# A change to a kernel

A Trainium2 kernel in raw Bass. Each change is traced through the code before it is run; then its result is given, and at the end why.

## The inputs

The reference program's inputs, by name, type and shape:

~~~text
L0_attn_x: float32 [8, 1024, 256]
L0_attn_phase: float32 [4, 256]
L0_attn_Wq: float32 [256, 1024]
L0_attn_bq: float32 [1024]
L0_attn_Wk: float32 [256, 1024]
L0_attn_bk: float32 [1024]
L0_attn_Wv: float32 [256, 1024]
L0_attn_bv: float32 [1024]
L0_attn_Wo: float32 [1024, 256]
L0_attn_bo: float32 [256]
L0_ffn_router_w: float32 [8, 256]
L0_ffn_router_b: float32 [8]
L0_ffn_temperature: float32 [1]
L0_ffn_wg: float32 [8, 256, 512]
L0_ffn_wp: float32 [8, 256, 512]
L0_ffn_wo: float32 [8, 512, 256]
~~~

## The kernel

This version passes the check below. Parts that the changes do not touch are left out, as marked.

~~~python
from contextlib import ExitStack
import concourse.bass as bass
from concourse import mybir
F32 = mybir.dt.float32
F32R = mybir.dt.float32r
BF16 = mybir.dt.bfloat16
I32 = mybir.dt.int32
ALU = mybir.AluOpType
ACT = mybir.ActivationFunctionType
AX = mybir.AxisListType
NB, S, D, H = 8, 1024, 256, 4
E, F = 8, 512
N = NB * S
NT = N // 128
NQ = NT // 4
NM = 2 * NT + E - 1
ITERS = 3
QE = 4
class Chain:
    def __init__(self, eng, sem):
        self.eng, self.sem, self.n = eng, sem, 0
    def __call__(self, ins):
        self.n += 1
        ins.then_inc(self.sem, 1)
        self.eng.wait_ge(self.sem, self.n)
def program(nc, x, phase, Wq, bq, Wk, bk, Wv, bv, Wo, bo, rw, rb, temp, wg, wp, wo, out):
    ctx = ExitStack()
    def sb(name, shape, dt=F32):
        return ctx.enter_context(nc.sbuf_tensor(name, shape, dt))
    def sem(name):
        return ctx.enter_context(nc.semaphore(name))
    with ctx:
        xf = x.rearrange("b s d -> (b s) d")
        of = out.rearrange("b s d -> (b s) d")
        xn_d = nc.dram_tensor("xn_d", [N, D], F32).ap()
        s_d = nc.dram_tensor("s_d", [N, D], F32).ap()
        u_d = nc.dram_tensor("u_d", [N, H * D], F32).ap()
        y_d = nc.dram_tensor("y_d", [2 * N + NM * 128, D], F32).ap()
# ... lines 39 to 45 stand in the diff
        AUX = sb("AUX", [128, 8192])
        Wv_s = AUX[:, 0:2048].rearrange("p (k n) -> p k n", k=2)
        WvT = AUX[:, 2048:4096].rearrange("p (c n) -> p c n", c=8)
        Wo_s = AUX[:, 4096:6144].rearrange("p (c n) -> p c n", c=8)
        bvT = AUX[:, 6144:6152]
        c4 = AUX[0:4, 6160:7184]
        big = [AUX[:, 512 * i:512 * i + 512] for i in range(12)]
        em = AUX[:, 6144:6144 + NM * 7]
# ... lines 54 to 60 stand in the diff
        XL = sb("XL", [128, 2, 512], F32R)
        XTJ = sb("XTJ", [128, 2, 4, 128])
        UN = sb("UN", [128, 3, 512])
        US = sb("US", [128, 2, 4, D])
        TM = sb("TM", [128, 512])
        AB = sb("AB", [128, 2, 512])
        AT = sb("AT", [128, 2, 128])
        RO = sb("RO", [128, 2, D])
# ... lines 69 to 73 left out
        YS = AUX[:, 2560:3072].rearrange("p (a d) -> p a d", a=2)
        toks = AUX[:, 3072:3072 + 2 * NM].bitcast(I32).rearrange("p (m o) -> p m o", o=2)
        gidx = AUX[:, 3072 + 2 * NM:3072 + 3 * NM].bitcast(I32)
        cY1, cY2, cN, cX, cS = (AUX[:, 3072 + 1024 * i:4096 + 1024 * i].rearrange("p (i d) -> p i d", d=D)
                                for i in range(5))
# ... lines 79 to 85 stand in the diff
        pht = sb("pht", [128, 8])
        php = sb("php", [128, 4, 8])
        trig = sb("trig", [128, 2, 8])
        bqk = sb("bqk", [128, 2, 8])
        bcs = sb("bcs", [128, 2, 2, 8])
        rstd = sb("rstd", [128, NT])
        l1 = big[11][:, 0:NT].bitcast(I32)
        l2 = big[11][:, NT:2 * NT].bitcast(I32)
        src = big[11][:, 2 * NT:6 * NT].bitcast(I32).rearrange("p (n k o) -> p n k o", k=2, o=2)
        Wst = ((US[:, 0, :, :].rearrange("p c d -> p (c d)"), US[:, 1, :, :].rearrange("p c d -> p (c d)")),
               (XB[:, :, :].rearrange("p i d -> p (i d)"), XTJ[:, :, :, :].rearrange("p k j r -> p (k j r)")))
        tok0 = UN[:, 2, 0:2 * NM].bitcast(I32).rearrange("p (m o) -> p m o", o=2)
        eoff = sb("eoff", [128, NM], I32)
        iom_i = eoff
        iom = big[10][:, 0:NM]
        ioe_i = sb("ioe_i", [128, E], I32)
        ioe = sb("ioe", [128, E])
        rwT = sb("rwT", [128, 2, E])
        rb_b = sb("rb_b", [128, E])
        tmp_b = sb("tmp_b", [128, 2])
        eps = sb("eps", [128, 1])
        i8 = sb("i8", [128, 2, E], I32)
        SS = sb("SS", [128, 2, 16])
# ... lines 109 to 117 stand in the diff
        RT = AB
        ps = [ctx.enter_context(nc.psum_tensor(f"ps{i}", [128, 512], F32)) for i in range(8)]
        RING = ps[0:3]
        pXT, pS, pR, pM = ps[3], ps[4:6], ps[6], ps[7]
        bT, bH, bP, bG = ps[4:8]
        mG, mP, mX, mH, mY = ps[0:2], ps[2:4], ps[4], ps[5], ps[6:8]
        s_wv, s_wo, s_qk, s_ph, s_sm = (sem(n) for n in ("s_wv", "s_wo", "s_qk", "s_ph", "s_sm"))
        s_x = [sem(f"s_x{i}") for i in range(NQ)]
        s_const = sem("s_const")
        s_io = sem("s_io")
# ... lines 128 to 134 stand in the diff
        s_sv, s_sa, s_sp = sem("s_sv"), sem("s_sa"), sem("s_sp")
        s_disp, s_eoff = sem("s_disp"), sem("s_eoff")
        s_z, s_sc, s_tl = sem("s_z"), sem("s_sc"), sem("s_tl")
        s_wgl, s_wol = sem("s_wgl"), sem("s_wol")
        s_xb, s_xt, s_xtc, s_xtd = sem("s_xb"), sem("s_xt"), sem("s_xtc"), sem("s_xtd")
        s_ch, s_ca, s_cd = sem("s_ch"), sem("s_ca"), sem("s_cd")
        s_s, s_sm1, s_sub, s_exp, s_ab, s_r2, s_atc, s_mx, s_ro = (
            sem(n) for n in ("s_s", "s_sm1", "s_sub", "s_exp", "s_ab", "s_r2", "s_atc", "s_mx", "s_ro"))
        s_uw = [sem(f"s_uw{i}") for i in range(3)]
        s_us = [sem("s_us0"), sem("s_us1")]
        s_rs = [sem("s_rs0"), sem("s_rs1")]
        s_g = [sem("s_g0"), sem("s_g1")]
        s_gt, s_gtc, s_u, s_gr, s_h, s_ht, s_htc, s_dn, s_ye = (
            sem(n) for n in ("s_gt", "s_gtc", "s_u", "s_gr", "s_h", "s_ht", "s_htc", "s_dn", "s_ye"))
# ... lines 149 to 154 stand in the diff
        for k in range(2, QE):
# ... lines 156 to 165 stand in the diff
            return ap[512 * q:512 * q + 512, :].rearrange("(i p) d -> p i d", p=128)
# ... lines 167 to 172 stand in the diff
        def _(e):
            e.dma_start(Wv_s, Wv.rearrange("(k p) n -> p k n", p=128)).then_inc(s_wv, 16)
            e.dma_start(Wo_s, Wo.rearrange("(c p) n -> p c n", p=128)).then_inc(s_wo, 16)
            for q in range(NQ):
                e.dma_start(X[:, 4 * q:4 * q + 4, :], blk(xf, q)).then_inc(s_x[q], 16)
# ... lines 178 to 196 stand in the diff
                j = c // 2
                e.wait_ge(s_ca, 24 * q + 16 + c + 1)
                e.dma_start(u_out[q, j, :, 512 * (c % 2):512 * (c % 2) + 512], UN[:, w % 3, :]).then_inc(s_uw[w % 3], 16)
            def load_u(n):
                w = 8 * (n // 4) + 8
                for i in range(3):
                    e.wait_ge(s_uw[i], 16 * ((w - i + 2) // 3))
                if n >= 2:
# ... lines 205 to 294 stand in the diff
            ch(e.memset(ident[:, :], 0.0))
            e.affine_select(out=ident[:, :], in_=ident[:, :], compare_op=ALU.not_equal, fill=1.0,
                            base=0, pattern=[[-1, 128]], channel_multiplier=1).then_inc(s_const, 1)
# ... lines 298 to 304 stand in the diff
            ch(e.memset(tok0, 0))
            e.iota(tok0[:, :, 0], [[1, NM]], base=2 * N, channel_multiplier=NM)
            e.drain().then_inc(s_io, 1)
            e.wait_ge(s_io, 1)
            e.dma_start(tok_d.rearrange("(p m) o -> p (m o)", p=128),
# ... lines 310 to 316 stand in the diff
            def xtj(q):
                e.wait_ge(s_xtd, 2 * q + 2)
                if q:
                    e.wait_ge(s_ch, 24 * q)
                for k in range(2):
                    e.tensor_tensor(XTJ[:, k, :, :],
                                    XH[:, k, :].bitcast(F32).rearrange("p (r j) -> p j r", j=4),
                                    XL[:, k, :].bitcast(F32).rearrange("p (r j) -> p j r", j=4),
                                    ALU.add).then_inc(s_xtj, 1)
# ... lines 326 to 328 left out
            for n in range(NT):
                if n in (4, 26):
                    xtj(n // 20 + 2)
                for k, l in enumerate((l1, l2)):
                    e.indirect_dma_start(tok_d, bass.IndirectOffsetOnAxis(l[:, n:n + 1], 0),
                                         src[:, n, k, :], None).then_inc(s_sc, 16)
            e.wait_ge(s_sc, 16 * 2 * NT)
            e.wait_ge(s_eoff, 1)
# ... lines 337 to 343 stand in the diff
                        e.wait_ge(s_gt, m - 1)
                    e.indirect_dma_start(XG[:, m % 2, :], None, xn_d,
                                         bass.IndirectOffsetOnAxis(gidx[:, m:m + 1], 0)).then_inc(s_g[m % 2], 16)
                if m >= 5:
                    e.wait_ge(s_ye, m - 4)
                    e.indirect_dma_start(y_d, bass.IndirectOffsetOnAxis(toks[:, m - 5, 0:1], 0),
                                         YS[:, (m - 5) % 2, :], None).then_inc(s_y[(m - 5) % 2], 16)
            def total(q):
                e.wait_ge(s_cl, 16 * loads[q])
                ch(e.tensor_tensor(cY1, cY1, cY2, ALU.add))
                e.tensor_tensor(cY1, cY1, cN, ALU.add).then_inc(s_ct, 1)
            for q in range(QE, NQ + 1):
                if q > QE:
                    total(q - 1)
                if q < NQ:
# ... lines 359 to 362 left out
                elif q < 2 * QE - 1:
                    total(q - QE + 1)
        @block.scalar
        def _(e):
# ... lines 367 to 384 left out
            for i in range(16):
# ... lines 386 to 388 left out
                    e.activation(tA[:, :], tA[:, :], ACT.Sqrt, bias=eps[:, 0:1]).then_inc(s_sd, 1)
                e.wait_ge(s_m, i + 1)
                e.activation(M_s[:, k, :].rearrange("p (j g o) -> p j g o", j=4, g=4)[:, 2 * jp:2 * jp + 2, g, :],
                             ps[i % 3][:, :].rearrange("p (j o) -> p j o", j=2), ACT.Copy).then_inc(s_mc, 1)
# ... lines 393 to 411 stand in the diff
                    e.wait_ge(s_r, i - 1)
                e.activation(RT[:, i % 2, 0:512], (bT, bH)[i % 2][:, :], ACT.Copy).then_inc(s_rtc, 1)
            sc, t, ex = big[0], big[1], big[2]
            side = {}
# ... lines 416 to 430 left out
            def silu(q):
                e.wait_ge(s_ct, order[q] + 1)
                e.activation(cY2, cY1, ACT.Silu).then_inc(s_cg, 1)
# ... lines 434 to 444 left out
            def segment(q0, q1):
                xt(q0, 0)
                xt(q0, 1)
                for q in range(q0, q1):
                    for c in range(24):
                        e.wait_ge(s_ch, 24 * q + c + 1)
                        b = RING[(24 * q + c) % 3][:, :]
                        if c < 16:
                            x, i = c // 8, c % 8
                            e.activation(QT[:, 2 * x, i % 2, :].rearrange("p (t h) -> p t h", h=H)[:, :, i // 2], b,
                                         ACT.Identity, bias=bcs[:, x, 0, i:i + 1],
                                         scale=trig[:, 0, i:i + 1]).then_inc(s_ca, 1)
                        else:
                            w = 8 * q + c - 16
                            if w >= 3:
                                e.wait_ge(s_uw[w % 3], 16 * (w // 3))
                            e.activation(UN[:, w % 3, :], b, ACT.Copy).then_inc(s_ca, 1)
                        if 24 * q + c in side:
                            side[24 * q + c]()
                        if (q, c) in silus:
                            silu(silus[q, c])
                        if q > q0 and q != 1 and c in (2, 5, 8, 11):
                            turned(4 * q - 4 + c // 3)
                        if q + 1 < q1 and c in (17, 20):
                            xt(q + 1, c // 20)
                    for i in range(4):
                        n = 4 * q + i
                        if q == 1:
# ... lines 473 to 478 stand in the diff
                    turned(4 * q1 - 4 + i)
            e.wait_ge(s_trig, 1)
            e.wait_ge(s_z, 16)
            segment(0, QE)
# ... lines 483 to 514 left out
            segment(QE, NQ)
        @block.tensor
        def _(e):
# ... lines 518 to 531 left out
            for i in range(16):
                k, g, jp = i // 8, i // 2 % 4, i % 2
                if i >= 3:
                    e.wait_ge(s_mc, i - 2)
# ... lines 536 to 540 left out
            for jp in range(2):
                e.wait_ge(s_mc, 14 + jp)
# ... lines 543 to 546 left out
            def rt(i):
# ... lines 548 to 550 left out
                for n in range(2):
                    for k in range(2):
                        mm = e.transpose((bT, bH)[i % 2][:, 256 * n + 128 * k:256 * n + 128 * k + 128],
                                         X[:, 2 * i + n, 128 * k:128 * k + 128], ident[:, :])
# ... lines 555 to 563 left out
            for i in range(NT // 2):
# ... lines 565 to 567 left out
            rmm(NT // 2 - 1)
            e.wait_ge(s_const, 3)
            side = {}
            def sink(it, k):
# ... lines 572 to 574 left out
                elif k == 1:
# ... lines 576 to 583 left out
            for it in range(ITERS):
                for k in range(3):
                    side[13 * it + (5, 7, 11)[k]] = lambda it=it, k=k: sink(it, k)
            side[13 * ITERS + 6] = sink_end
# ... lines 588 to 594 stand in the diff
                    mm = e.transpose(pXT[:, 128 * i:128 * i + 128], XB[:, i, 128 * k:128 * k + 128], ident[:, :])
                mm.then_inc(s_xt, 1)
            def ring(n):
                if n >= 3:
# ... lines 599 to 612 left out
            def turn(n):
                e.wait_ge(s_ab, n + 1)
                if n >= 1:
                    e.wait_ge(s_atc, n)
                for c in range(4):
                    mm = e.matmul(pR[:, 32 * c:32 * c + 32], AB[:, n % 2, 128 * c:128 * c + 128], Rm[:, :],
                                  start=True, stop=True)
# ... lines 620 to 626 stand in the diff
                    mm = e.matmul(pM[32 * c:32 * c + 32, 256 * (n % 2):256 * (n % 2) + 256],
                                  AT[:, n % 2, 32 * c:32 * c + 32], US[:, n % 2, c, :], start=True, stop=True)
                mm.then_inc(s_mx, 1)
            def segment(q0, q1):
                xt(q0, 0)
                xt(q0, 1)
                for q in range(q0, q1):
                    e.wait_ge(s_xtc, 2 * q + 2)
                    e.wait_ge(s_xtd, 2 * q + 2)
                    for c in range(24):
# ... lines 637 to 640 left out
                                    mm = e.matmul(b[:, :], w[:, k, 128 * c:128 * c + 128], xx[:, k, :],
                                                  start=(k == 0 and w is WH and xx is XH), stop=(k == 1 and w is WL))
                        else:
                            if c == 16:
# ... lines 645 to 656 stand in the diff
                        if q > q0 and q != 1 and c in (2, 5, 8, 11):
                            turn(4 * q - 4 + c // 3)
                        if q > q0 and q != 1 and c in (4, 7, 10, 13):
                            mix(4 * q - 5 + c // 3)
                        if q + 1 < q1 and c in (17, 20):
# ... lines 662 to 673 left out
                for i in range(4):
                    turn(4 * q1 - 4 + i)
                    if i:
                        mix(4 * q1 - 5 + i)
# ... lines 678 to 684 stand in the diff
                e.wait_ge(s_g[m % 2], 16 * (m // 2 + 1))
                if m >= 1:
                    e.wait_ge(s_gtc, m)
                for k in range(2):
# ... lines 689 to 691 left out
            def up(m):
# ... lines 693 to 697 left out
                for b, base in ((mG[m % 2], 0), (mP[m % 2], 16384)):
                    for k in range(2):
                        mm = e.matmul(b[:, :], XGT[:, m % 2, k, :], WM[:, bass.ds(off[m] + (base + 512 * k), 512)],
# ... lines 701 to 709 left out
            def down(m):
# ... lines 711 to 715 left out
                for c in range(4):
                    mm = e.matmul(mY[m % 2][:, 0:256], HT[:, m % 2, c, :],
                                  WM[:, bass.ds(off[m] + (8192 + 256 * c), 256)], start=(c == 0), stop=(c == 3))
                mm.then_inc(s_dn, 1)
            e.wait_ge(s_wgl, 32)
            e.wait_ge(s_eoff, 1)
            e.wait_ge(s_gi, 1)
            e.wait_ge(s_pm, 4 * QE)
# ... lines 724 to 735 left out
            segment(QE, NQ)
        @block.vector
        def _(e):
# ... lines 739 to 745 left out
            ch(e.tensor_scalar(t0, t0, MAGIC, None, ALU.add))
            ch(e.tensor_scalar(t0, t0, -MAGIC, None, ALU.add))
            ch(e.scalar_tensor_tensor(r, t0, -TWO_PI_HI, pht[:, :], ALU.mult, ALU.add))
            ch(e.scalar_tensor_tensor(r, t0, -TWO_PI_LO, r, ALU.mult, ALU.add))
            ch(e.tensor_scalar(r, r, -PI, PI, ALU.max, ALU.min))
            ch(e.scalar_tensor_tensor(t2, r, -1.0, r, ALU.mult, ALU.max))
            e.tensor_scalar(t2, t2, -1.0, 1.5707963267948966, ALU.mult, ALU.add).then_inc(s_sinv, 1)
# ... lines 753 to 758 left out
            e.tensor_reduce(maskt[:, :], ident[:, :].rearrange("p (t h) -> p t h", h=H), AX.X, ALU.add)
            ch(e.tensor_reduce(Rm[:, :].rearrange("p (r h) -> p r h", h=H),
                               ident[:, :].rearrange("p (r j h) -> p r h j", j=4, h=H), AX.X, ALU.add))
            for q in range(NQ):
                e.wait_ge(s_x[q], 16)
                for i in range(4):
                    ins = e.bn_stats(st[:, 4 * q + i, :], X[:, 4 * q + i, :])
            ch(ins)
            ch(e.tensor_tensor(mean[:, :], st[:, :, 1], st[:, :, 4], ALU.add))
            ch(e.tensor_tensor(rstd[:, :], st[:, :, 1], st[:, :, 4], ALU.subtract))
            ch(e.tensor_scalar(mean[:, :], mean[:, :], 0.5, None, ALU.mult))
            ch(e.scalar_tensor_tensor(rstd[:, :], rstd[:, :], 0.25, rstd[:, :], ALU.mult, ALU.mult))
            ch(e.tensor_tensor(tA[:, :], st[:, :, 2], st[:, :, 5], ALU.add))
            e.wait_ge(s_const, 3)
            e.scalar_tensor_tensor(tA[:, :], tA[:, :], 1.0 / D, rstd[:, :], ALU.mult, ALU.add).then_inc(s_var, 1)
            e.wait_ge(s_sd, 1)
            ch(e.reciprocal(rstd[:, :], tA[:, :]))
            for n in range(NT):
                e.tensor_scalar(X[:, n, :], X[:, n, :], mean[:, n:n + 1], rstd[:, n:n + 1],
                                ALU.subtract, ALU.mult).then_inc(s_xn, 1)
            e.wait_ge(s_qk, 64)
            for k in range(2):
                for w in range(2):
                    cols = slice(1024 * w, 1024 * w + 1024)
# ... lines 783 to 794 stand in the diff
                return a.rearrange("p (n e) -> p n e", e=E)
            def bie(a):
                return a.rearrange("p (b i e) -> p b i e", b=NB, i=8)
            def over_e(a):
                return a[:, :, None].broadcast_to([128, NT, E])
            def over_n(a):
                return a[:, None, :].broadcast_to([128, NT, E])
            def over_i(a):
                return a.rearrange("p (b e) -> p b e", e=E)[:, :, None, :].broadcast_to([128, NB, 8, E])
            side = {}
            e.wait_ge(s_sm, 16 * 6)
            e.wait_ge(s_c4d, 16 * 4)
            e.wait_ge(s_mc, 18)
# ... lines 808 to 812 left out
            e.wait_ge(s_r, NT // 2)
            ch(e.tensor_tensor(ne(sc), ne(bG[:, :]), over_n(rb_b[:, :]), ALU.add))
            ch(e.reciprocal(tmp_b[:, 1:2], tmp_b[:, 0:1]))
            ch(e.tensor_scalar(sc, sc, tmp_b[:, 1:2], None, ALU.mult))
            def sink(it, k):
                if k == 0:
                    ch(e.tensor_reduce(m64, ne(sc), AX.X, ALU.max))
                    e.tensor_tensor(ne(t), ne(sc), over_e(m64), ALU.subtract).then_inc(s_sv, 1)
                elif k == 1:
                    e.wait_ge(s_sa, 4 * it + 1)
                    e.tensor_reduce(s64, ne(ex), AX.X, ALU.add).then_inc(s_sv, 1)
                elif k == 2:
                    e.wait_ge(s_sa, 4 * it + 2)
                    ch(e.tensor_tensor(ne(sc), ne(t), over_e(l64), ALU.subtract))
                    e.tensor_reduce(cm, sc.rearrange("p (b i e) -> p b e i", b=NB, i=8), AX.X,
                                    ALU.max).then_inc(s_sv, 1)
                elif k == 3:
                    e.wait_ge(s_sp, 3 * it + 1)
                    ch(e.tensor_reduce(cmx[0:64, 0:1], bP[0:64, 0:128], AX.X, ALU.max))
                    e.tensor_scalar(dg[0:64, :], ident[0:64, 0:64], cmx[0:64, 0:1], None, ALU.mult).then_inc(s_sv, 1)
                elif k == 4:
                    e.wait_ge(s_sp, 3 * it + 2)
                    e.tensor_tensor(bie(t), bie(sc), over_i(bP[:, 256:320]), ALU.subtract).then_inc(s_sv, 1)
                elif k == 5:
                    e.wait_ge(s_sa, 4 * it + 3)
                    e.tensor_reduce(cs, ex.rearrange("p (b i e) -> p b e i", b=NB, i=8), AX.X,
                                    ALU.add).then_inc(s_sv, 1)
                else:
                    e.wait_ge(s_sa, 4 * it + 4)
                    ins = e.tensor_tensor(bie(sc), bie(t), over_i(l64), ALU.subtract)
# ... lines 843 to 852 left out
            def top(g, v, f, oh):
                ch(e.tensor_reduce(v, ne(g), AX.X, ALU.max))
                ch(e.tensor_tensor(ne(t), ne(g), over_e(v), ALU.is_equal))
                ch(e.tensor_tensor(ne(t), ne(t), over_n(ioe[:, :]), ALU.mult))
                ch(e.tensor_reduce(f, ne(t), AX.X, ALU.max))
                ch(e.tensor_tensor(ne(oh), over_n(ioe[:, :]), over_e(f), ALU.is_equal))
            def gates():
                e.wait_ge(s_sa, 4 * ITERS + 1)
                ch(e.tensor_reduce(s64, ne(ex), AX.X, ALU.add))
                ch(e.tensor_scalar(s64, s64, 1e-8, None, ALU.add))
                ch(e.reciprocal(m64, s64))
                ch(e.tensor_tensor(ne(ex), ne(ex), over_e(m64), ALU.mult))
            def top1():
                top(ex, v1, f1, oh1)
                ch(e.scalar_tensor_tensor(sc, oh1, -4.0, ex, ALU.mult, ALU.add))
            def top2():
                top(sc, v2, f1, oh2)
                e.tensor_tensor(sel, oh1, oh2, ALU.add).then_inc(s_sv, 1)
                ch(e.tensor_tensor(den, v1, v2, ALU.add))
                ch(e.tensor_scalar(den, den, 1e-8, None, ALU.add))
                ch(e.reciprocal(rec, den))
                e.wait_ge(s_io, 2)
                e.tensor_tensor(src[:, :, 0, 1].bitcast(F32), v1, rec, ALU.mult)
                e.tensor_tensor(src[:, :, 1, 1].bitcast(F32), v2, rec, ALU.mult)
            def place():
                e.wait_ge(s_sp, 3 * ITERS + 1)
                ch(e.tensor_copy(tT.rearrange("p (e n) -> p e n", e=E), bP[:, :].rearrange("p (n e) -> p e n", e=E)))
                ch(e.tensor_tensor_scan(cum, one, tT, 0.0, ALU.mult, ALU.add))
                ch(e.tensor_tensor(t, cum, tT, ALU.subtract))
                c8 = cum.rearrange("p (e n) -> p e n", e=E)[:, :, NT - 1]
                e8 = t.rearrange("p (e n) -> p e n", e=E)[:, :, 0]
                cnt, ntf, tend, tst, off = (sm[12][:, 8 * i:8 * i + 8] for i in range(5))
                ch(e.tensor_tensor(cnt, c8, e8, ALU.subtract))
                ch(e.tensor_scalar(i8[:, 0, :], cnt, 127.0, None, ALU.add))
                ch(e.tensor_scalar(i8[:, 1, :], i8[:, 0, :], 7, None, ALU.arith_shift_right))
                ch(e.tensor_copy(ntf, i8[:, 1, :]))
                ch(e.tensor_tensor_scan(tend, one[:, 0:8], ntf, 0.0, ALU.mult, ALU.add))
                ch(e.tensor_tensor(tst, tend, ntf, ALU.subtract))
                ch(e.scalar_tensor_tensor(off, tst, 128.0, e8, ALU.mult, ALU.subtract))
                ch(e.tensor_tensor(ne(pos), ne(bG[:, :]), t.rearrange("p (e n) -> p n e", e=E), ALU.add))
                ch(e.tensor_tensor(ne(pos), ne(pos), over_n(off), ALU.add))
                for k, (oh, p, l) in enumerate(((oh1, sm[13].bitcast(I32), l1), (oh2, sm[13].bitcast(I32), l2))):
                    ch(e.tensor_tensor(t, oh, pos, ALU.mult))
                    ch(e.tensor_reduce(m64, ne(t), AX.X, ALU.add))
# ... lines 897 to 900 left out
                    ins = e.scalar_tensor_tensor(l, lo, float(NM), hi, ALU.mult, ALU.add)
# ... lines 902 to 905 left out
                ch(e.tensor_tensor(em3, iom[:, :, None].broadcast_to([128, NM, 7]),
                                   tend[:, None, 0:7].broadcast_to([128, NM, 7]), ALU.is_ge))
                ch(e.tensor_reduce(iom[:, :], em3, AX.X, ALU.add))
                e.tensor_scalar(eoff[:, :], iom[:, :], 1024.0, None, ALU.mult).then_inc(s_eoff, 1)
            side[41] = gates
# ... lines 911 to 916 stand in the diff
            def g4(a, n):
                return a[:, n % 2, :].rearrange("p (c g) -> p c g", g=H)
            diag = maskt[:, None, :, None].broadcast_to([128, 4, 32, H])
            def soft_a(n):
                e.wait_ge(s_s, n + 1)
                e.tensor_tensor(TM[:, :].rearrange("p (c t g) -> p c t g", c=4, g=H),
                                pS[n % 2][:, :].rearrange("p (c t g) -> p c t g", c=4, g=H), diag,
                                ALU.mult).then_inc(s_sm1, 1)
                e.wait_ge(s_sm1, n + 1)
                ch(e.tensor_reduce(g4(SS, n), TM[:, :].rearrange("p (c t g) -> p c g t", c=4, g=H), AX.X, ALU.add))
                ch(e.tensor_reduce(sx[:, 0, :], g4(SS, n), AX.X, ALU.max))
                e.tensor_tensor(g4(SS, n), g4(SS, n), sx[:, 0, :, None].broadcast_to([128, 4, 4]),
                                ALU.subtract).then_inc(s_sub, 1)
            def soft_b(n):
                e.wait_ge(s_exp, n + 1)
                ch(e.tensor_reduce(sx[:, 1, :], g4(SE, n), AX.X, ALU.add))
                ch(e.reciprocal(sx[:, 2, :], sx[:, 1, :]))
                e.tensor_tensor(SA[:, n % 8, :].rearrange("p (c g) -> p c g", g=H), g4(SE, n),
                                sx[:, 2, :, None].broadcast_to([128, 4, 4]), ALU.mult).then_inc(s_sa2, 1)
            def spread(n):
                e.wait_ge(s_sa2, n + 1)
                if n >= 2:
                    e.wait_ge(s_r2, n - 1)
# ... lines 940 to 960 stand in the diff
                for q in range(q0, q1):
                    for c in range(24):
                        if c < 16:
                            e.wait_ge(s_ca, 24 * q + c + 1)
                            x, i = c // 8, c % 8
                            e.tensor_scalar(QT[:, 2 * x + 1, i % 2, :].rearrange("p (t h) -> p t h", h=H)[:, :, i // 2],
                                            RING[(24 * q + c) % 3][:, :], bqk[:, x, i:i + 1], trig[:, 1, i:i + 1],
                                            ALU.add, ALU.mult).then_inc(s_cd, 1)
                        if 24 * q + c in side:
                            side[24 * q + c]()
# ... lines 971 to 976 stand in the diff
                            early(silus[q, c - 1])
                        if q + 1 < q1 and c in (17, 20):
                            xt(q + 1, c // 20)
# ... lines 980 to 1002 stand in the diff
            for m in range(NM):
                e.wait_ge(s_gr, m + 1)
                if m >= 2:
                    e.wait_ge(s_ht, m - 1)
                e.tensor_tensor(HS[:, m % 2, :], GR[:, :], mP[m % 2][:, :], ALU.mult).then_inc(s_h, 1)
            segment(QE, NQ)
# ... lines 1009 to 1011 left out
def kernel(**inputs):
# ... lines 1013 to 1018 left out
    for name in _INS:
        a = _np.ascontiguousarray(inputs[name])
        arrays[f"in_{name}_dram"] = a
        args.append(nc.dram_tensor(f"in_{name}_dram", a.shape, _mybir.dt.from_np(a.dtype), kind="ExternalInput").ap())
    o = nc.dram_tensor("out_0_dram", (NB, S, D), _mybir.dt.float32, kind="ExternalOutput").ap()
    program(nc, *args, o)
    r = _run(nc, [arrays], core_ids=[0])
    return r.results[0]["out_0_dram"]
~~~

## The check

Each version is built for the chip and then run in the instruction-level simulator with its race detector on. The run must end, and the outputs must be finite and agree with the reference within bounds. A version can fail by a data race, a semaphore race, a deadlock, NaN or inf, wrong values, a read of memory that it has not written, or a refusal by the build. The simulator fills memory that was never written with NaN and refuses most reads of bytes that still belong to an earlier tile. The race detector takes semaphore waits and drains, with what follows from them, as order. Queue order serves between TensorE's matmuls and transposes, except in the row-tile case below; on another engine it does not order a compute instruction's write after an earlier compute instruction's read, whatever the distance. It also counts as data races, when nothing orders them, two engines on one PSUM bank and 32-partition quadrant, reads included; two matmuls from different row tiles of one tiling mode into one bank and quadrant; and two Pool instructions in which different Q7 cores both read or both write the same 16 partitions, the cores being counted from each operand's start partition. A wait on an engine's compute instruction covers its earlier compute instructions. Most reads of SBUF or PSUM bytes last written under another tensor's name are refused, padding included.

## Change 1, to the kernel above

~~~diff
--- before.py
+++ after.py
@@ -39,7 +39,6 @@
         tok_d = nc.dram_tensor("tok_d", [NM * 128, 2], I32).ap()
         m_d = nc.dram_tensor("m_d", [128, 8192], F32).ap()
         brow_d = nc.dram_tensor("brow_d", [32, 128], F32).ap()
-        bsp_d = nc.dram_tensor("bsp_d", [3, 32, 128], BF16).ap()
         WM = sb("WM", [128, 24576])
         X = WM[:, 0:NT * D].rearrange("p (n d) -> p n d", d=D)
         M_s = WM[:, 16384:24576].rearrange("p (k n) -> p k n", k=2)
@@ -54,7 +53,7 @@
         sm = [AUX[:, 7168 + 64 * i:7168 + 64 * i + 64] for i in range(14)]
         WH = sb("WH", [128, 2, 2048], F32R)
         WL = sb("WL", [128, 2, 2048], F32R)
-        bias3 = sb("bias3", [128, 2, 512], BF16)
+        BR = sb("BR", [128, D])
         QT = WM[:, 0:16384].rearrange("p (x c n) -> p x c n", x=4, c=2)
         XB = sb("XB", [128, 4, D])
         XH = sb("XH", [128, 2, 512], F32R)
@@ -79,7 +78,6 @@
         ident = sb("ident", [128, 128])
         ones = sb("ones", [128, 128])
         upper = AUX[:, 8064:8192]
-        onesb = sb("onesb", [128, 128], BF16)
         bo_b = sb("bo_b", [128, D])
         maskt = sb("maskt", [128, 32])
         Rm = sb("Rm", [128, 32])
@@ -109,9 +107,6 @@
         SE = sb("SE", [128, 2, 16])
         SA = sb("SA", [128, 8, 16])
         sx = sb("sx", [128, 3, 4])
-        b48 = UN[0:32, 0, 0:128]
-        b48r = UN[0:32, 0, 128:256]
-        bsp = UN[0:32, 0, 256:448].bitcast(BF16).rearrange("p (s n) -> p s n", s=3)
         mean = UN[:, 1, 0:NT]
         tA = UN[:, 1, 64:64 + NT]
         st = UN[:, 1, 128:128 + 6 * NT].rearrange("p (n s) -> p n s", s=6)
@@ -128,7 +123,7 @@
         s_pc = sem("s_pc")
         s_vc, s_ac = sem("s_vc"), sem("s_ac")
         s_sinv, s_sina, s_trig = sem("s_sinv"), sem("s_sina"), sem("s_trig")
-        s_c4d, s_b48, s_bsp, s_bspd, s_b3 = (sem(n) for n in ("s_c4d", "s_b48", "s_bsp", "s_bspd", "s_b3"))
+        s_c4d, s_b3, s_ub = (sem(n) for n in ("s_c4d", "s_b3", "s_ub"))
         s_wvt, s_wvtc, s_m, s_mc = sem("s_wvt"), sem("s_wvtc"), sem("s_m"), sem("s_mc")
         s_var, s_sd, s_xn = sem("s_var"), sem("s_sd"), sem("s_xn")
         s_rt, s_rtc, s_r = sem("s_rt"), sem("s_rtc"), sem("s_r")
@@ -149,6 +144,7 @@
         s_y = [sem("s_y0"), sem("s_y1")]
         s_cl, s_cs, s_ct, s_cg, s_co = (sem(n) for n in ("s_cl", "s_cs", "s_ct", "s_cg", "s_co"))
         s_eo, s_wsp, s_md, s_ml, s_xtj, s_gi = (sem(n) for n in ("s_eo", "s_wsp", "s_md", "s_ml", "s_xtj", "s_gi"))
+        s_o = sem("s_o")
         s_sa2, s_pm = sem("s_sa2"), sem("s_pm")
         block = ctx.enter_context(nc.Block())
         items = [0, 1, QE]
@@ -156,10 +152,10 @@
             items += [k, QE - 1 + k]
         items += range(2 * QE - 1, NQ)
         order = {q: k for k, q in enumerate(items)}
-        loads = {q: sum(17 if p < QE else 16 for p in items[:k + 1]) for k, q in enumerate(items)}
+        loads = {q: sum(8 if p < QE else 7 for p in items[:k + 1]) for k, q in enumerate(items)}
         silus = {(QE, 8): 0, (QE, 18): 1}
         for k in range(2, QE):
-            silus[QE - 1 + k, 22] = k
+            silus[QE - 1 + k, 24] = k
         for q in range(QE, NQ - 1):
             silus[q + 1, 2] = q
         def blk(ap, q):
@@ -167,6 +163,10 @@
         def rows(ap, q):
             v = ap[S * (q // 2):S * (q // 2) + S, :].rearrange("(h z i r) d -> z h r i d", h=H, z=2, i=4)
             return v[q % 2]
+        def halves(q):
+            h = 2 * (q % 2)
+            v = xn_d[S * (q // 2):S * (q // 2) + S, :].rearrange("(z p h) d -> p h z d", z=2, h=H)
+            return v[:, h:h + 2, :, :]
         u_out = u_d.rearrange("(q r j) n -> q j r n", r=128, j=4)
         u_in = u_d.rearrange("t (g d) -> (t g) d", g=H).rearrange("(x c p) d -> x p c d", c=4, p=128)
         @block.sync
@@ -178,19 +178,27 @@
             for w, ap in ((0, Wq), (1, Wk)):
                 for k in range(2):
                     e.dma_start(Wst[w][k], ap[128 * k:128 * k + 128, :]).then_inc(s_qk, 16)
+            e.wait_ge(s_mc, 18)
+            for j in range(4):
+                e.dma_start(brow_d[8 * j:8 * j + 8, :].rearrange("(g a) n -> g (a n)", g=4),
+                            c4[:, 256 * j:256 * j + 256]).then_inc(s_c4d, 16)
             for q in range(NQ):
                 e.wait_ge(s_xn, 4 * q + 4)
-                e.dma_start(blk(xn_d, q), X[:, 4 * q:4 * q + 4, :]).then_inc(s_x[q], 16)
+                for a in range(2):
+                    e.dma_start(halves(q)[:, a, :, :], X[:, 4 * q + 2 * a:4 * q + 2 * a + 2, :]).then_inc(s_x[q], 16)
             def load_xb(q):
-                e.wait_ge(s_x[q], 32)
+                e.wait_ge(s_x[q], 48)
                 if q:
                     e.wait_ge(s_xt, 2 * q)
-                e.dma_start(XB[:, :, :], blk(xn_d, q)).then_inc(s_xb, 16)
+                for a in range(2):
+                    e.dma_start(XB[:, 2 * a:2 * a + 2, :], halves(q)[:, a, :, :]).then_inc(s_xb, 16)
             for q in range(NQ):
-                e.wait_ge(s_x[q], 32)
+                e.wait_ge(s_x[q], 48)
             e.wait_ge(s_wsp, 1)
             load_xb(0)
-            e.wait_ge(s_mc, 16)
+            e.wait_ge(s_c4d, 16 * 4)
+            for k in range(8):
+                e.dma_start(BR[16 * k:16 * k + 16, :], brow_d.rearrange("(x a) n -> x (a n)", a=2)).then_inc(s_b3, 16)
             e.dma_start(m_d, WM[:, 16384:24576]).then_inc(s_md, 16)
             def write_u(q, c):
                 w = 8 * q + c
@@ -205,90 +213,83 @@
                     e.wait_ge(s_mx, n - 1)
                 e.dma_start(US[:, n % 2, :, :], u_in[n]).then_inc(s_us[n % 2], 16)
             def store_r(n):
-                if n < 4 * QE:
-                    e.wait_ge(s_pm, n + 1)
-                    e.dma_start(s_d[128 * n:128 * n + 128, :], RO[:, n % 2, :]).then_inc(s_rs[n % 2], 16)
+                e.wait_ge(s_pm, n + 1)
+                e.dma_start(s_d[128 * n:128 * n + 128, :], RO[:, n % 2, :]).then_inc(s_rs[n % 2], 16)
+            def store_c(q):
+                if q < QE:
+                    e.wait_ge(s_co, q + 1)
                 else:
-                    e.wait_ge(s_ro, n - 4 * QE + 1)
-                    for h in range(H):
-                        e.dma_start(rows(of, n // 4)[h, :, n % 4, :], RO[h:128:4, n % 2, :]).then_inc(s_rs[n % 2], 16)
+                    e.wait_ge(s_ro, 4 * (q - QE) + 4)
+                for h in range(H):
+                    e.dma_start(rows(of, q)[h], cX[h:128:4]).then_inc(s_o, 16)
             def load_c(q):
-                k = order[q]
-                if k:
-                    p = items[k - 1]
-                    if p < QE:
-                        e.wait_ge(s_co, p + 1)
-                    else:
-                        e.wait_ge(s_ro, 4 * (p - QE) + 4)
+                yield e.dma_start(cY1, blk(y_d, q)).then_inc(s_cl, 16)
+                yield e.dma_start(cY2, blk(y_d[N:2 * N, :], q)).then_inc(s_cl, 16)
+                yield e.dma_start(cN, blk(xn_d, q)).then_inc(s_cl, 16)
+                if q < QE:
+                    yield e.dma_start(cS, blk(s_d, q)).then_inc(s_cl, 16)
+                e.wait_ge(s_o, 64 * order[q])
                 for h in range(H):
-                    e.dma_start(cY1[h:128:4], rows(y_d, q)[h]).then_inc(s_cl, 16)
-                for h in range(H):
-                    e.dma_start(cY2[h:128:4], rows(y_d[N:2 * N, :], q)[h]).then_inc(s_cl, 16)
-                for h in range(H):
-                    e.dma_start(cN[h:128:4], rows(xn_d, q)[h]).then_inc(s_cl, 16)
-                for h in range(H):
-                    e.dma_start(cX[h:128:4], rows(xf, q)[h]).then_inc(s_cl, 16)
-                if q < QE:
-                    if q:
-                        e.wait_ge(s_eo, 64 * q)
-                    e.dma_start(cS, blk(s_d, q)).then_inc(s_cl, 16)
-            def store_e(k):
-                e.wait_ge(s_co, k + 1)
-                for h in range(H):
-                    e.dma_start(rows(of, k)[h], cS[h:128:4]).then_inc(s_eo, 16)
+                    yield e.dma_start(cX[h:128:4], rows(xf, q)[h]).then_inc(s_cl, 16)
             def results(q, q1):
                 for n in range(4 * q - 4, 4 * q):
                     if n % 4 < 2:
                         load_u(n + 2)
-                    store_r(n)
-            def segment(q0, q1):
-                for q in range(q0, q1 + 1):
-                    if q < q1:
-                        if q + 1 < NQ:
-                            load_xb(q + 1)
-                        if q > q0 and q != 1:
-                            results(q, q1)
-                        if q == QE:
-                            store_e(0)
-                            load_c(1)
-                        elif QE < q < 2 * QE - 1:
-                            load_c(q - QE + 1)
-                        elif q >= 2 * QE - 1:
-                            load_c(q)
-                        for c in range(8):
-                            write_u(q, c)
-                            if q == QE and c == 4:
-                                store_e(1)
-                                load_c(QE)
-                        if QE < q < 2 * QE - 1:
-                            store_e(q - QE + 1)
-                            load_c(q)
-                        if q == 1:
-                            results(q, q1)
-                        load_u(4 * q)
-                        load_u(4 * q + 1)
-                    else:
-                        if q1 == QE:
-                            e.wait_ge(s_md, 16)
-                            e.dma_start(WM[:, 16384:24576].rearrange("p (a f) -> p a f", f=F),
-                                        wp.rearrange("e (k p) f -> p (e k) f", p=128)).then_inc(s_wgl, 16)
+                        if q == QE == q1 and n % 4 == 1:
                             e.wait_ge(s_s, 4 * QE)
                             e.dma_start(WM[:, 0:8192].rearrange("p (a f) -> p a f", f=F),
                                         wg.rearrange("e (k p) f -> p (e k) f", p=128)).then_inc(s_wgl, 16)
                             e.dma_start(WM[:, 8192:16384].rearrange("p (a d) -> p a d", d=D),
                                         wo.rearrange("e (c p) d -> p (e c) d", p=128)).then_inc(s_wol, 16)
+                    if n < 4 * QE:
+                        store_r(n)
+            def segment(q0, q1):
+                for q in range(q0, q1):
+                    if q + 1 < NQ:
+                        load_xb(q + 1)
+                    if q > q0 and q != 1:
                         results(q, q1)
+                    ld = iter(())
+                    if q == QE:
+                        store_c(0)
+                        for _ in load_c(1):
+                            pass
+                    elif QE < q:
+                        store_c(q - 1)
+                        ld = load_c(q - QE + 1 if q < 2 * QE - 1 else q)
+                    for c in range(8):
+                        write_u(q, c)
+                        if q == QE and c == 4:
+                            store_c(1)
+                            ld = load_c(QE)
+                        for _ in range(2):
+                            next(ld, None)
+                    for _ in ld:
+                        pass
+                    if q == 1:
+                        results(q, q1)
+                    load_u(4 * q)
+                    load_u(4 * q + 1)
+                    if QE < q < 2 * QE - 1:
+                        store_c(q - QE + 1)
+                        for _ in load_c(q):
+                            pass
+                if q1 == QE:
+                    e.wait_ge(s_md, 16)
+                    e.dma_start(WM[:, 16384:24576].rearrange("p (a f) -> p a f", f=F),
+                                wp.rearrange("e (k p) f -> p (e k) f", p=128)).then_inc(s_wgl, 16)
+                results(q1, q1)
             segment(0, QE)
             e.wait_ge(s_u, NM)
             e.dma_start(WM[:, 16384:24576], m_d).then_inc(s_ml, 16)
             for i in range(2):
                 e.wait_ge(s_rs[i], 16 * 2 * QE)
                 e.wait_ge(s_y[i], 16 * ((NM - i + 1) // 2))
-            load_c(0)
+            for _ in load_c(0):
+                pass
             segment(QE, NQ)
-            e.wait_ge(s_eo, 64 * QE)
-            for i in range(2):
-                e.wait_ge(s_rs[i], 16 * (2 * QE + 4 * (NT // 2 - 2 * QE)))
+            store_c(NQ - 1)
+            e.wait_ge(s_o, 64 * NQ)
         @block.gpsimd
         def _(e):
             ch = Chain(e, s_pc)
@@ -298,7 +299,6 @@
             ch(e.memset(ones[:, :], 1.0))
             e.affine_select(out=upper, in_=ones[:, :], compare_op=ALU.is_gt, fill=0.0,
                             base=0, pattern=[[1, 128]], channel_multiplier=-1).then_inc(s_const, 1)
-            e.memset(onesb[:, :], 1.0)
             e.memset(eps[:, :], 1e-5).then_inc(s_const, 1)
             e.iota(iom_i[:, :], [[1, NM]], base=0, channel_multiplier=0)
             e.iota(ioe_i[:, :], [[-1, E]], base=E, channel_multiplier=0)
@@ -310,7 +310,8 @@
                         tok0.rearrange("p m o -> p (m o)")).then_inc(s_z, 16)
             e.wait_ge(s_mc, 18)
             for k in range(2):
-                e.iota(src[:, :, k, 0], [[128, NT]], base=k * N, channel_multiplier=1)
+                e.iota(src[:, :, k, 0].rearrange("p (b h z) -> p b h z", b=NB, h=H), [[S, NB], [1, H], [512, 2]],
+                       base=k * N, channel_multiplier=H)
             e.drain().then_inc(s_io, 1)
             e.wait_ge(s_io, 2)
             e.wait_ge(s_z, 16)
@@ -337,7 +338,7 @@
             e.dma_start(toks.rearrange("p m o -> p (m o)"), tok_d.rearrange("(p m) o -> p (m o)", p=128)).then_inc(s_tl, 16)
             e.wait_ge(s_gi, 1)
             for q in range(NQ):
-                e.wait_ge(s_x[q], 32)
+                e.wait_ge(s_x[q], 48)
             for m in range(NM + 5):
                 if m < NM:
                     if m >= 2:
@@ -393,19 +394,6 @@
             for jp in range(2):
                 e.wait_ge(s_m, 17 + jp)
                 e.activation(c4[:, 512 * jp:512 * jp + 512], ps[(16 + jp) % 3][0:4, :], ACT.Copy).then_inc(s_mc, 1)
-            e.wait_ge(s_mc, 18)
-            for j in range(4):
-                e.dma_start(brow_d[8 * j:8 * j + 8, :].rearrange("(g a) n -> g (a n)", g=4),
-                            c4[:, 256 * j:256 * j + 256]).then_inc(s_c4d, 16)
-            e.wait_ge(s_c4d, 16 * 4)
-            e.dma_start(b48, brow_d).then_inc(s_b48, 16)
-            e.wait_ge(s_bsp, 1)
-            e.dma_start(bsp_d.rearrange("s p n -> p s n"), bsp).then_inc(s_bspd, 16)
-            e.wait_ge(s_bspd, 16)
-            for g in range(4):
-                e.dma_start(bias3[32 * g:32 * g + 3, :, :],
-                            bsp_d.rearrange("s p n -> s (p n)")
-                            .rearrange("s (a g n) -> s a g n", a=2, g=4)[:, :, g, :]).then_inc(s_b3, 16)
             for i in range(NT // 2):
                 e.wait_ge(s_rt, i + 1)
                 if i >= 2:
@@ -473,6 +461,8 @@
                             turned(n - 4)
                         e.wait_ge(s_sub, n + 1)
                         e.activation(SE[:, n % 2, :], SS[:, n % 2, :], ACT.Exp, scale=1.0 / 16).then_inc(s_exp, 1)
+                        if i == 1 and (q, 24) in silus:
+                            silu(silus[q, 24])
                 if q1 == NQ:
                     silu(NQ - 1)
                 for i in range(4):
@@ -588,7 +578,7 @@
             def xt(q, k):
                 n = 2 * q + k
                 if k == 0:
-                    e.wait_ge(s_xb, 16 * (q + 1))
+                    e.wait_ge(s_xb, 32 * (q + 1))
                 if n:
                     e.wait_ge(s_xtd, n)
                 for i in range(4):
@@ -620,7 +610,7 @@
                 mm.then_inc(s_r2, 1)
             def mix(n):
                 e.wait_ge(s_atc, n + 1)
-                e.wait_ge(s_us[n % 2], 16 * (n // 2 + 1))
+                e.wait_ge(s_ub, n + 1)
                 if n >= 1:
                     e.wait_ge(s_pm, n)
                 for c in range(4):
@@ -645,12 +635,10 @@
                                 e.wait_ge(s_xtj, 2 * q + 2)
                                 if q == QE:
                                     e.wait_ge(s_ml, 16)
-                            a, g = c - 16, c % 4
-                            e.matmul(b[:, :], onesb[32 * g:32 * g + 3, :], bias3[32 * g:32 * g + 3, a // 4, :],
-                                     start=True, stop=False)
+                            a = c - 16
                             for k in range(2):
                                 mm = e.matmul(b[:, :], XTJ[:, k, a // 2, :], M_s[:, k, 512 * a:512 * a + 512],
-                                              start=False, stop=(k == 1))
+                                              start=(k == 0), stop=(k == 1))
                         mm.then_inc(s_ch, 1)
                         if 24 * q + c in side:
                             side[24 * q + c]()
@@ -678,7 +666,6 @@
                 mix(4 * q1 - 1)
             e.wait_ge(s_wsp, 1)
             e.wait_ge(s_mc, 18)
-            e.wait_ge(s_b3, 64)
             segment(0, QE)
             off = {}
             def gt(m):
@@ -783,12 +770,6 @@
                     ch(e.tensor_copy(WH[:, k, cols], Wst[w][k]))
                     ins = e.tensor_tensor(WL[:, k, cols], Wst[w][k], WH[:, k, cols].bitcast(F32), ALU.subtract)
             ins.then_inc(s_wsp, 1)
-            e.wait_ge(s_b48, 16)
-            ch(e.tensor_copy(bsp[:, 0, :], b48))
-            ch(e.tensor_tensor(b48r, b48, bsp[:, 0, :], ALU.subtract))
-            ch(e.tensor_copy(bsp[:, 1, :], b48r))
-            ch(e.tensor_tensor(b48r, b48r, bsp[:, 1, :], ALU.subtract))
-            e.tensor_copy(bsp[:, 2, :], b48r).then_inc(s_bsp, 1)
             sc, t, ex, oh1, oh2, sel, tT, cum, one, pos = big[0:10]
             m64, s64, l64, cm, cmx, dg, cs = sm[0:7]
             def ne(a):
@@ -911,6 +892,7 @@
             side[42] = top1
             side[44] = top2
             side[46] = place
+            e.wait_ge(s_b3, 16 * 8)
             def xt(q, k):
                 e.wait_ge(s_xtc, 2 * q + k + 1)
                 e.tensor_tensor(XL[:, k, :], pXT[:, :], XH[:, k, :].bitcast(F32), ALU.subtract).then_inc(s_xtd, 1)
@@ -940,21 +922,25 @@
                 e.tensor_tensor(AB[:, n % 2, :].rearrange("p (c t g) -> p c t g", c=4, g=H),
                                 SA[:, n % 8, :].rearrange("p (c g) -> p c g", g=H)[:, :, None, :]
                                 .broadcast_to([128, 4, 32, H]), diag, ALU.mult).then_inc(s_ab, 1)
+            def biased(n):
+                e.wait_ge(s_us[n % 2], 16 * (n // 2 + 1))
+                u = US[:, n % 2, :, :]
+                e.tensor_tensor(u, u, BR[:, None, :].broadcast_to([128, 4, D]), ALU.add).then_inc(s_ub, 1)
             def mixed(n):
                 e.wait_ge(s_mx, n + 1)
                 if n >= 2:
-                    e.wait_ge(s_rs[n % 2], 16 * (n // 2 + 3 * max(n // 2 - 2 * QE, 0)))
+                    e.wait_ge(s_rs[n % 2], 16 * min(n // 2, 2 * QE))
                 r, i = RO[:, n % 2, :], n % 4
                 e.tensor_tensor(r, pM[:, 256 * (n % 2):256 * (n % 2) + 256], bo_b[:, :], ALU.add).then_inc(s_pm, 1)
                 if n >= 4 * QE:
                     e.wait_ge(s_pm, n + 1)
                     e.wait_ge(s_cg, order[n // 4] + 1)
                     ch(e.tensor_tensor(r, r, cY2[:, i, :], ALU.mult))
-                    e.tensor_tensor(r, r, cX[:, i, :], ALU.add).then_inc(s_ro, 1)
+                    e.tensor_tensor(cX[:, i, :], r, cX[:, i, :], ALU.add).then_inc(s_ro, 1)
             def early(k):
                 e.wait_ge(s_cg, order[k] + 1)
                 ch(e.tensor_tensor(cS, cS, cY2, ALU.mult))
-                e.tensor_tensor(cS, cS, cX, ALU.add).then_inc(s_co, 1)
+                e.tensor_tensor(cX, cS, cX, ALU.add).then_inc(s_co, 1)
             def segment(q0, q1):
                 xt(q0, 0)
                 xt(q0, 1)
@@ -971,6 +957,7 @@
                         if q > q0 and q != 1:
                             if c in (0, 3, 6, 9):
                                 spread(4 * q - 4 + c // 3)
+                                biased(4 * q - 4 + c // 3)
                             if c in (5, 8, 11, 14):
                                 mixed(4 * q - 5 + c // 3)
                         if silus.get((q, c - 1), QE) < QE:
@@ -980,23 +967,31 @@
                     if q == 1:
                         spread(0)
                         spread(1)
+                        biased(0)
+                        biased(1)
                     for i in range(4):
                         n = 4 * q + i
                         soft_a(n)
                         if i:
                             soft_b(n - 1)
+                        if i == 2 and (q, 24) in silus:
+                            early(silus[q, 24])
                         if q == 1:
                             mixed(i)
                             if i < 2:
                                 spread(i + 2)
+                                biased(i + 2)
                     soft_b(4 * q + 3)
                 n = 4 * q1 - 4
                 spread(n)
+                biased(n)
                 spread(n + 1)
+                biased(n + 1)
                 for i in range(4):
                     mixed(n + i)
                     if i < 2:
                         spread(n + i + 2)
+                        biased(n + i + 2)
             segment(0, QE)
             e.wait_ge(s_tl, 16)
             e.tensor_scalar(gidx, toks[:, :, 0], N - 1, None, ALU.bitwise_and).then_inc(s_gi, 1)
~~~

### Trace

1. The hunks in order.
   - `bsp_d`, `bias3`, `onesb`, `b48`, `b48r` and `bsp` go. `BR` [128, 256] F32 arrives, with `s_ub` and `s_o`.
   - `loads` becomes 8/7, and two `silus` keys move to column 24.
   - `halves(q)` is new. `xn_d` stores and `XB` loads are split in two, with thresholds 48 and 32.
   - The c4-to-`brow_d` DMAs move to sync, which also loads `BR`.
   - `store_c` replaces `store_e` and the final output stores. `load_c` becomes a generator, and the wg/wo loads move into `results`.
   - Pool: one memset is gone, and the `src` iota has a new pattern.
   - Scalar: the bias DMAs are gone, and a silu is added at i == 1.
   - Tensor: `mix` waits on `s_ub`, the bias matmul is gone, and so is the `s_b3` wait.
   - Vector: the splits are gone, `biased` is added, `mixed` and `early` write `cX`, and an early is added at i == 2.

2. Row permutation. `rows` puts token 256h+128z+32i+r at partition 4r+h, column i of quarter 2b+z. With cY1 read through `blk`, the DRAM row must be 512z+128i+4r+h. With s = 32i+r that is 512z+4s+h. `halves` uses `(z p h)`, so row 512z+4p+h. X tile 4q+i in a batch holds token 512(q%2)+128i+p, so h = 2(q%2)+i//2 and z = i%2. Half a takes tiles 4q+2a and 4q+2a+1, which are z = 0 and 1. The rows match. XB comes back through the same view, in token order.

3. Does the iota give the same row? Tile n = 8b+2h+z; pattern `[[S, NB], [1, H], [512, 2]]` with multiplier 4 gives 1024b+h+512z+4p. Tile 13, p 5: b=1, h=2, z=1 gives 1024+2+512+20 = 1558, the formula's row. `gidx` masks with 8191, so gather and scatter agree with `xn_d` and `y_d`.

4. Bias. `brow_d` row 8j+2g+a holds c4[g, 256j+128a+...], so pair x = 4j+g is one 256-wide bias. `u_in` puts index 4t+g at 512n+128c+p, so p%4 = g and (p//4)%4 = t%4 = j. The period is 16 partitions, and the eight `BR[16*k:16*k+16]` loads fill all 128. They follow `s_c4d` 64, and vector waits `s_b3` 128 before any `biased`. Every added operand is F32 in SBUF. The ring matmul now starts with k == 0, so the bank is opened correctly.

5. What went with the removed waits? Tensor lost `s_b3` 64. UN slot 0 no longer holds b48. Slot 1 (mean, tA, st) is last read before `s_wsp`, which tensor still awaits; slot 2 has the scalar wait on `s_z`. c4 overlaps sm[0] at columns 7168–7183; vector still waits `s_c4d` 64 before its router work. QT overwrites X only after `s_xb` 32, issued after every `s_x[q]` reached 48: 16 for the load plus 2·16 for the stores. `m_d` follows `s_mc` 18.

6. Could the early `s_mc` 18 wait on sync form a cycle? All X, Wv, Wo, Wq and Wk loads are issued before it, and the Sqrt inside scalar's loop needs `s_var`, which needs X loads and `s_const`. No printed line there needs an xn store. The omitted small loads and M matmuls are not printed.

7. US path. `load_u(n)` waits `s_mx` n-1, `biased(n)` waits `s_us`, and `mix(n)` waits `s_ub` n+1. At q=2: biased(4) at c=0 and biased(5) at c=3 need loads issued at the end of q=1. biased(6) at c=6 needs load_u(6), hence mix(4) at tensor c=4, whose s_ub 5 is given at c=0. load_u(7) sits after store_r(4), which needs mixed(4) at vector c=5, and needs mix(5) at c=7. biased(7) is at c=9. No cycle. At the tail, load_u(14) needs mix(12), and load_u(15) needs mix(13), which follows turn(14); spread(14) precedes biased(14), so this closes. At q=1, biased(2) follows mixed(0), which implies mix(0). The matching tensor lines are left out, but mixed(i) already demanded mix(i) by then.

8. Order of combine items: 0,1,4,2,5,3,6,7,...,15. Sync at q=4: store 0, load 1, store 1, load 4. At q=5: store 4, load 2, store 2, load 5. At q=6: store 5, load 3, store 3, load 6. At q=7: store 6, load 7. At q=15: store 14, load 15, then the final store. Each load follows the store of the item before it, so its Y, N and S buffers are finished with (`s_co` or `s_ro`), and cX waits `s_o` 64·order. The counts 8 (three, cS, four cX) and 7 match `loads`. The final `s_o` is 64·16, and the last `s_ro` is 4·11+4 = 48, the number of increments.

9. Deadlock around the moved silu? store_c(4) at q=5 needs mixed(19), vector c=14; write_u starts at c=16, so load 2 flows behind the UN ring. total(2), silu(2) after Exp(21), then early(2) at i=2 give `s_co` 3, which store_c(2) awaits before load 5. load_u(20) and load_u(21) were already issued. The loads of total(5) are issued before q=6 needs them. At q=4, early(0) at c=9 frees load 1, silu(1) at c=18 and early(1) at c=19 precede write_u(4,4), whose column is 20. Lines 359–362 are not printed, but the printed totals keep the item order.

10. RO is no longer stored for n >= 16. Can mixed(n+2) overwrite RO before the final add of mixed(n) has read it? In between, mixed(n+1) waits `s_pm` n+2, an increment of a vector instruction after that add, so the wait covers the read. At n=16 and 17, `s_rs` 128 covers all eight stores of the slot. The cX stores wait on the final `s_ro` of a quarter, so they read finished bytes.

11. Weights: wg and wo wait `s_s` 16, so QT's last reads are over. wp follows `s_md` and the last write_u(3,7), after all M_s reads. SBUF shrinks by more than BR adds.

12. The riskiest new access is the reuse of RO without a store wait, closed by `e.wait_ge(s_pm, n + 1)` in the mixed between; next is in-place cX, closed by `s_o` 64·order. Nothing traced fails; the remaining doubt lies in unprinted lines. The forecast is a pass.

Verdict before the run: it passes the check (chance of passing: 85 in 100).

### Result

The version passed the check.

## Why change 1 passed

A near version deadlocked:

~~~text
DeadlockException: Deadlock detected!
simulate(): machine quiescent with 57 timeline(s) still parked — deadlock:
  core 0 I-17572: parked on SemWait { wait: SyncWait { sync_type: semaphore, id: 160, ant_name: Some("s_sm1"), wait_mode: sem_ge_imm, wait_value: Some(21), wait_reg: None }, receive_overhead_ns: 29 }
  core 0 I-22069: parked on SemWait { wait: SyncWait { sync_type: semaphore, id: 191, ant_name: Some("s_cg"), wait_mode: sem_ge_imm, wait_value: Some(4), wait_reg: None }, receive_overhead_ns: 7 }
[cut]
~~~

From that version to this one:

~~~diff
--- before.py
+++ after.py
@@ -156,5 +156,5 @@
         silus = {(QE, 8): 0, (QE, 18): 1}
         for k in range(2, QE):
-            silus[QE - 1 + k, 22] = k
+            silus[QE - 1 + k, 24] = k
         for q in range(QE, NQ - 1):
             silus[q + 1, 2] = q
@@ -263,15 +263,16 @@
                             store_c(1)
                             ld = load_c(QE)
-                        next(ld, None)
+                        for _ in range(2):
+                            next(ld, None)
                     for _ in ld:
                         pass
+                    if q == 1:
+                        results(q, q1)
+                    load_u(4 * q)
+                    load_u(4 * q + 1)
                     if QE < q < 2 * QE - 1:
                         store_c(q - QE + 1)
                         for _ in load_c(q):
                             pass
-                    if q == 1:
-                        results(q, q1)
-                    load_u(4 * q)
-                    load_u(4 * q + 1)
                 if q1 == QE:
                     e.wait_ge(s_md, 16)
@@ -461,4 +462,6 @@
                         e.wait_ge(s_sub, n + 1)
                         e.activation(SE[:, n % 2, :], SS[:, n % 2, :], ACT.Exp, scale=1.0 / 16).then_inc(s_exp, 1)
+                        if i == 1 and (q, 24) in silus:
+                            silu(silus[q, 24])
                 if q1 == NQ:
                     silu(NQ - 1)
@@ -972,4 +975,6 @@
                         if i:
                             soft_b(n - 1)
+                        if i == 2 and (q, 24) in silus:
+                            early(silus[q, 24])
                         if q == 1:
                             mixed(i)
~~~

The tightest place is the silu of a quarter whose combine loads sync issues while scalar still fills the UN ring. `load_c(2)` yields eight DMAs, and `total(2)` needs all of them before the `s_ct` 4 that `silu(2)` awaits.

In the near version sync issued one DMA per `write_u`. The eighth came after `write_u(5, 7)`, which waits `s_ca` 24·5+16+7+1 = 144, the activation of column 23. `silu(2)` stood after column 22 on the same scalar stream, ahead of that activation, so the two waited on each other.

The message fits. `s_cg` 4 is `order[2] + 1`, the wait in `early(2)`. `s_sm1` 21 is likely tensor, before reusing a `pS` bank for scores 22; those tensor lines are not printed, and the scalar and sync waits are cut.

Now two `next(ld, None)` run per write, so all eight are issued after `write_u(5, 3)`, column 19. `silu(silus[q, 24])` also follows column 23 and Exp(21). By the code, either edit alone breaks this cycle (not run). `early(2)` moves behind it, and `load_u(20)` and `load_u(21)` no longer queue behind `store_c(2)`.

The deciding rule comes from the code: each engine issues its waits in program order, so a producer must not need a later instruction of its waiter's stream.

On a chip. No chip run of this version is shown, and a pass in the simulator leaves that open.

The trace in hindsight. The forecast was right. Step 9 decided it: silu(2) after Exp(21), then early(2), then `store_c(2)`. It said "load 2 flows behind the UN ring" without counting that eight DMAs at two per write end at `write_u(5, 3)`, nor that the last ring wait is 144. With the silu past column 23 the conclusion still holds.



Steps 6, 7 and 9 rested partly on left-out tensor, scalar and Pool lines; the pass settles those doubts for the simulator. It also settles the RO reuse of step 10 there. Step 12 ranked RO and cX above the silu placement, which is where the near version broke.

To carry over. When DMA issue is interleaved with waits on another engine's progress, count after which wait the last DMA is issued, and check that the consumer that needs it does not stand earlier in that engine's stream than the instruction that satisfies the wait.
